# A change to a kernel

A Trainium2 kernel in raw Bass. Each change is traced through the code before it is run; then its result is given, and at the end why.

## The inputs

The reference program's inputs, by name, type and shape:

~~~text
L0_attn_x: float32 [4, 2048, 512]
L0_attn_norm_w: float32 [512]
L0_attn_in_proj_w: float32 [2320, 512]
L0_attn_conv_w: float32 [1280, 4]
L0_attn_conv_b: float32 [1280]
L0_attn_dt_bias: float32 [16]
L0_attn_A_log: float32 [16]
L0_attn_D: float32 [16]
L0_attn_gnorm_w: float32 [1024]
L0_attn_out_proj_w: float32 [512, 1024]
L0_ffn_w_router: float32 [512, 64]
L0_ffn_b_router: float32 [64]
L0_ffn_we_gate: float32 [64, 512, 256]
L0_ffn_we_up: float32 [64, 512, 256]
L0_ffn_we_down: float32 [64, 256, 512]
L0_ffn_ws_gate: float32 [512, 256]
L0_ffn_ws_up: float32 [512, 256]
L0_ffn_ws_down: float32 [256, 512]
L0_c: float32 [4, 512]
L0_wmod: float32 [512, 3072]
~~~

## The kernel

This version passes the check below. Parts that the changes do not touch are left out, as marked.

~~~python
import concourse.bass as bass
from concourse import mybir
from contextlib import ExitStack
FP32 = mybir.dt.float32
FP32R = mybir.dt.float32r
I32 = mybir.dt.int32
U32 = mybir.dt.uint32
ALU = mybir.AluOpType
ACT = mybir.ActivationFunctionType
AX = mybir.AxisListType
P = 128
BATCH, SEQ, DM = 4, 2048, 512
TOKENS = BATCH * SEQ
NCH = TOKENS // P
CPB = SEQ // P
KD = DM // P
DI = 1024
KI = DI // P
NH, HD = 16, 64
NE = 10
TAPS = 4
DIN = 2 * DI + 2 * P + NH
EXPERTS, TOPK, FF = 64, 8, 256
GROUPS, TOPG = 8, 4
KF = FF // P
WPE = KD * 2 * FF + KF * DM
LN_EPS = 1e-5
ROUTED_SCALE = 2.5
PAIR = 2 * P
NPAIR = TOKENS * TOPK // PAIR + EXPERTS
NBLK = 2 * NPAIR
# ... lines 32 to 37 left out
def at_least(eng, sem, value):
    if isinstance(value, int) and value <= 0:
        return
    eng.wait_ge(sem, value)
class Order:
    def __init__(self, eng, sem, per):
        self.eng, self.sem, self.per = eng, sem, per
    def begin(self, chunk):
        self.base, self.n = chunk * self.per, 0
    def mark(self, ins):
        ins.then_inc(self.sem, 1)
        self.n += 1
        return self.n
    def wait(self, n=None):
        self.eng.wait_ge(self.sem, self.base + (self.n if n is None else n))
    def wait_apart(self, passed):
        wait_apart(self.eng, self.sem, self.base + self.n, passed)
    def end(self):
        assert self.n == self.per, (self.n, self.per)
def program(nc, x, c_t, w_mod, w_in, conv_w, conv_b, dt_bias, a_log, d_skip, norm_w, gnorm_w,
            w_out, w_router, b_router, w_experts, w_shared, out):
    mod_dram = nc.dram_tensor("mod_dram", (BATCH, 6 * DM), FP32, kind="Internal").ap()
    x1_dram = nc.dram_tensor("x1_dram", (TOKENS, DM), FP32, kind="Internal").ap()
    h2_dram = nc.dram_tensor("h2_dram", (TOKENS, DM), FP32, kind="Internal").ap()
    list_dram = nc.dram_tensor("list_dram", (LIST, 1), FP32, kind="Internal").ap()
    y_dram = nc.dram_tensor("y_dram", (NBLK * P, DM), FP32, kind="Internal").ap()
    with ExitStack() as top:
# ... lines 65 to 70 left out
        bank = [top.enter_context(nc.psum_tensor(f"bank{i}", [P, 1024], FP32)) for i in range(4)]
        def half(i):
            return bank[i // 2][:, (i % 2) * 512:(i % 2) * 512 + 512]
# ... lines 74 to 93 left out
def mixer(nc, top, sem, tile, bank, half, env):
# ... lines 95 to 101 left out
    with ExitStack() as ph:
# ... lines 103 to 107 left out
        conv_w = sb("conv_w", [P, NE, TAPS])
        conv_b = sb("conv_b", [P, NE])
        dt_bias = sb("dt_bias", [P, NH])
        a_neg = sb("a_neg", [P, NH])
        d_skip = sb("d_skip", [P, NH])
        norm_w = sb("norm_w", [P, KD])
        gnorm_w = sb("gnorm_w", [P, KI])
        w_router = sb("w_router", [P, KD, EXPERTS])
# ... lines 116 to 118 left out
        raw = sb("raw", [P, 2, NE, TAPS - 1 + P])
        state = sb("state", [P, DI])
# ... lines 121 to 129 left out
        with ExitStack() as st:
# ... lines 131 to 146 left out
            with nc.Block() as block:
# ... lines 148 to 195 left out
                def _(act):
# ... lines 197 to 205 left out
                    for k in range(KI):
                        nc.scalar.activation(w_out[:, k, :], w_out[:, k, :], ACT.Copy,
                                             scale=gnorm_w[:, k:k + 1]).then_inc(s_act_set, 1)
# ... lines 209 to 219 left out
                def _(dve):
# ... lines 221 to 235 left out
                    for m in range(6):
# ... lines 237 to 245 left out
                        else:
# ... lines 247 to 255 left out
                            nc.vector.tensor_tensor(row, mod_abs[:], mod_sign[:], ALU.mult).then_inc(s_mod, 1)
# ... lines 257 to 262 stand in the diff
        st1 = sb("st1", [P, 6])
# ... lines 264 to 269 left out
        junk = sb("junk", [P, DI], mybir.dt.bfloat16)
# ... lines 271 to 275 left out
        xn_t = sb("xn_t", [P, KD, P])
        acc = sb("acc", [P, NE, P])
        xbc = sb("xbc", [P, 2, NE, P])
        gz = sb("gz", [P, DI])
        sp_x = sb("sp_x", [P, NH])
        sp_a = sb("sp_a", [P, NH])
        sp_u = sb("sp_u", [P, NH])
        sp_r = sb("sp_r", [P, NH])
        sp_s = sb("sp_s", [P, NH])
        sp_q = sb("sp_q", [P, NH])
        sp_p = sb("sp_p", [P, NH])
# ... lines 287 to 289 left out
        xt = sb("xt", [P, DI])
# ... lines 291 to 293 left out
        eacs = sb("eacs", [P, 3 * NH])
        etk = sb("etk", [P, NH])
        x1s = sb("x1s", [P, DI])
        x2s = sb("x2s", [P, DI])
        lm = sb("lm", [P, NH * P])
        tmp_s = sb("tmp_s", [P, DI])
        y = sb("y", [P, DI])
        ssq2 = sb("ssq2", [P, 1])
# ... lines 302 to 304 left out
        x1 = sb("x1", [P, 2, DM])
# ... lines 306 to 308 left out
        rs2 = sb("rs2", [P, 1])
        nm2 = sb("nm2", [P, 1])
        hn2 = sb("hn2", [P, DM])
        h2 = sb("h2", [P, 2, DM])
        h2_t = sb("h2_t", [P, KD, P])
        trt = sb("trt", [P, EXPERTS])
# ... lines 315 to 337 left out
        x1_st = [sem("x1_st0"), sem("x1_st1")]
# ... lines 339 to 345 stand in the diff
                 "hn2_done h2_half h2_done h2T_ps h2T_sb rt_ps rt_th sc_done picked_done rank_ps rank_done pos_done "
                 "dve_sp ln1_var ln1_rs ln2_var ln2_rs rr_var r2_var dve_e dve_f dve_b dve_t1 dve_t2 dve_l").split()
        S = {n: sem(n) for n in names}
# ... lines 349 to 366 left out
        def heads(t, n=NH, w=HD):
            return t.rearrange("p (h w) -> p h w", h=n)
        def per_head(t, w=HD):
            return t.unsqueeze(2).to_broadcast([P, t.shape[1], w])
# ... lines 371 to 381 left out
        with nc.Block() as block:
# ... lines 383 to 401 left out
            def _(pool):
                def step(e, f, c, t, q, p):
                    if t is not None:
# ... lines 405 to 408 left out
                        nc.gpsimd.tensor_scalar(nm2[:], mv2[:, 0:1], rs2[:], -1.0, ALU.mult, ALU.mult).then_inc(S["ln2_stat"], 1)
# ... lines 410 to 412 left out
                        nc.gpsimd.tensor_tensor(h2[:, 1 - p, :], hn2[:], modrow(SC_B, t), ALU.mult).then_inc(S["h2_half"], 1)
                        pool.wait_ge(S["h2_half"], t + 1)
                        nc.gpsimd.tensor_tensor(h2[:, 1 - p, :], h2[:, 1 - p, :], modrow(SH_B, t), ALU.add).then_inc(S["h2_done"], 1)
                    if e is not None:
                        pool.wait_ge(S["ln1_var"], e + 1)
                        at_least(pool, S["hn_done"], e)
# ... lines 419 to 424 stand in the diff
                        pool.wait_ge(S["h_half"], e + 1)
                        nc.gpsimd.tensor_tensor(h[:], h[:], modrow(SH_A, e), ALU.add).then_inc(S["h_done"], 1)
                        wait_apart(pool, S["ssq_done"], e + 1, passed)
# ... lines 428 to 433 stand in the diff
                            pool.indirect_dma_start(
# ... lines 435 to 451 stand in the diff
                        at_least(pool, S["yn_done"], c)
                        nc.gpsimd.tensor_tensor(r2[:], r2e[:], minus_half[:], ALU.pow).then_inc(S["r2_done"], 1)
# ... lines 454 to 462 left out
                    pool.wait_ge(list_st[p], 16 * TOPK * NCH // 2)
# ... lines 464 to 473 stand in the diff
                        at_least(act, S["yadd_done"], c)
                        nc.scalar.copy(xt[:], bank[1][:]).then_inc(S["xt_sb"], 1)
                        act.wait_ge(S["small_sb"], c + 1)
                        at_least(act, S["yoff_sb"], c)
                        at_least(act, S["x2s_done"], c)
# ... lines 479 to 496 stand in the diff
                        nc.scalar.activation(junk[:, 0:DM], h[:], ACT.Square, accum_out=ssq[:]).then_inc(S["ssq_done"], 1)
                    if f is not None:
                        act.wait_ge(S["carry"], f + 1)
                        for g in range(3):
                            act.wait_ge(S["xbc_ps"], 3 * f + g + 1)
# ... lines 502 to 507 stand in the diff
                        nc.scalar.activation(xr[:], h[:], ACT.Copy, scale=rr[:]).then_inc(S["xr_done"], 1)
                    if t is not None:
# ... lines 510 to 534 stand in the diff
                        act.wait_ge(S["r2_done"], c + 1)
                        nc.scalar.activation(y[:], y[:], ACT.Copy, scale=r2[:]).then_inc(S["yn_done"], 1)
                        act.wait_ge(S["yT_ps"], c + 1)
                        at_least(act, S["out_ps"], c)
                        nc.scalar.copy(y_t[:].rearrange("p k t -> p (k t)"), bank[2][:]).then_inc(S["yT_sb"], 1)
                steps(act, step)
            @block.tensor
            def _(pe):
                def step(e, f, c, t, q, p):
                    if c is not None:
# ... lines 545 to 551 left out
                        pe.wait_ge(S["dt_done"], c + 1)
                        nc.tensor.matmul(half(4)[:, 0:P], xbc[:, p, 8, :], xbc[:, p, 9, :], start=True, stop=True)
                        nc.tensor.transpose(half(4)[:, P:2 * P], xbc[:, p, 8, :], ident[:])
# ... lines 555 to 561 stand in the diff
                            dst = bank[3] if j == 0 else bank[1]
                            for i in range(8):
                                hh = 8 * j + i
                                last = nc.tensor.matmul(dst[:, i * P:(i + 1) * P], dta[:, hh:hh + 1].to_broadcast([P, P]),
# ... lines 566 to 594 left out
                    if c is not None:
                        pe.wait_ge(S["seg_done"], 2 * c + 1)
                        at_least(pe, S["state_done"], c)
                        for j in range(2):
# ... lines 599 to 607 stand in the diff
                                                    x2s[:, j * 512:(j + 1) * 512], start=True, stop=True)
                        last.then_inc(S["states_ps"], 1)
                        pe.wait_ge(S["x1s_done"], c + 1)
                        pe.wait_ge(S["m_done"], 2 * c + 2)
                        for hh in range(NH):
# ... lines 613 to 626 stand in the diff
                            if j == 1:
                                pe.wait_ge(S["dt_raw"], f + 1)
                            for k in range(KD):
                                last = nc.tensor.matmul(half(j), xn_t[:, k, :], w_in[:, k, j * 512:(j + 1) * 512],
                                                        start=(k == 0), stop=(k == KD - 1))
                            last.then_inc(S["z_ps"], 1)
# ... lines 633 to 644 left out
                    if c is not None:
                        pe.wait_ge(S["yT_sb"], c + 1)
                        pe.wait_ge(S["yoff_sb"], c + 1)
# ... lines 648 to 651 left out
            @block.vector
# ... lines 653 to 664 stand in the diff
                        tt(gm[:], half(4)[:, 0:P], tri[:], ALU.mult)
                        at_least(dve, S["exps"], c)
                        back.mark(nc.vector.tensor_copy(acs[:, 0:2 * NH], half(4)[:, 2 * P:2 * P + 2 * NH]))
                        back.wait()
                        tt(acs[:, 2 * NH:3 * NH], acs[:, NH:2 * NH], acs[:, 0:NH], ALU.subtract).then_inc(S["small_sb"], 1)
# ... lines 670 to 683 left out
                    if c is not None:
# ... lines 685 to 699 left out
                        tt(heads(x1s[:]), heads(xt[:]), per_head(dt[:]), ALU.mult).then_inc(S["x1s_done"], 1)
                    if c is not None:
                        for j in range(2):
                            dve.wait_ge(S["l_exp"], 2 * c + j + 1)
                            tt(heads(lm[:, j * DI:(j + 1) * DI], 8, P), heads(lm[:, j * DI:(j + 1) * DI], 8, P),
# ... lines 705 to 727 stand in the diff
                        at_least(dve, S["yT_ps"], c)
                        tt(heads(y[:]), heads(bank[3][:]), per_head(eacs[:, 0:NH]), ALU.mult).then_inc(S["yoff_sb"], 1)
                        dve.wait_ge(S["states_ps"], c + 1)
                        dve.wait_ge(S["tmps_done"], c + 1)
                        tt(state[:], tmp_s[:], bank[2][:], ALU.add).then_inc(S["state_done"], 1)
# ... lines 733 to 736 left out
                    if c is not None:
                        dve.wait_ge(S["ydiag_ps"], c + 1)
                        dve.wait_ge(S["yoff_sb"], c + 1)
                        back.mark(tt(y[:], y[:], bank[1][:], ALU.add))
                        back.wait()
                        dve.wait_ge(S["xd_done"], c + 1)
                        tt(y[:], y[:], xt[:], ALU.add).then_inc(S["yadd_done"], 1)
# ... lines 744 to 786 stand in the diff
# ... lines 787 to 789 left out
                        route.mark(tt(ohs[:], oh[:], sc[:].unsqueeze(1).to_broadcast([P, TOPK, EXPERTS]), ALU.mult))
                        route.wait()
# ... lines 792 to 816 stand in the diff
                        place.mark(nc.vector.tensor_reduce(wsum[:], wk[:], AX.X, ALU.add))
                        place.wait()
                        place.mark(ts(winv[:], wsum[:], 1e-20, None, ALU.add))
                        place.wait()
                        place.mark(nc.vector.reciprocal(winv[:], winv[:]))
# ... lines 822 to 828 stand in the diff
                        ts(sp_r[:], sp_x[:], 0.0, None, ALU.max).then_inc(S["dve_sp"], 1)
                        dve.wait_ge(S["dve_sp"], 2 * f + 1)
                        stt(out=dt[:], in0=sp_m[:], scalar=2.0, in1=sp_r[:], op0=ALU.mult, op1=ALU.add).then_inc(S["dve_sp"], 1)
# ... lines 832 to 870 left out
def tables(nc, top, sem, tile, bank, half, env):
    ident, tri, tri_strict, ones, count = (env[k] for k in ("ident", "tri", "tri_strict", "ones", "count"))
    E = EXPERTS
    idx = tile(top, "idx", [P, LCOLS], I32)
    tab_e = tile(top, "tab_e", [1, NPAIR], I32)
    tab_col = tile(top, "tab_col", [1, NPAIR], I32)
    tab_end = tile(top, "tab_end", [1, E], I32)
# ... lines 878 to 964 left out
def experts(nc, top, sem, tile, bank, half, env, tab):
    ident, h2_dram, y_dram, w_d = env["ident"], env["h2_dram"], env["y_dram"], env["w_experts"]
    SLOTS, WSLOTS = 4, 3
    passed = env["sems"]["passed"]
    idx, tab_e, tab_col, tab_end = tab["idx"], tab["tab_e"], tab["tab_col"], tab["tab_end"]
    iota_e, base, out_rows = env["iota_e"], tab["base"], tab["rows"]
    top_e, top_r = (env[k][:].rearrange("p n k -> p (n k)") for k in ("top_e", "top_r"))
    with ExitStack() as st:
# ... lines 973 to 975 left out
        w_hi = sb("w_hi", [P, 2, WPE], FP32R)
        w_lo = sb("w_lo", [P, 2, WPE], FP32R)
        w_flat = w[:].rearrange("p s n -> p (s n)")
# ... lines 979 to 985 left out
        h_hi = sb("h_hi", [P, 2, KF * P], FP32R)
        h_lo = sb("h_lo", [P, 2, KF * P], FP32R)
# ... lines 988 to 990 left out
        y_st = [sem(f"y_st{i}") for i in range(SLOTS)]
# ... lines 992 to 994 left out
        S = {n: sem("e_" + n) for n in names}
        def entry(t, i):
            return t[0:1, i:i + 1] if isinstance(i, int) else t[0:1, bass.ds(i, 1)]
        def steps(eng, step):
# ... lines 999 to 1003 left out
            for b in range(NBLK - SLOTS, NBLK + 2):
# ... lines 1005 to 1016 stand in the diff
                last = nc.tensor.matmul(acc, a, b, start=(i == 0), stop=(i == len(terms) - 1))
            return last
        with nc.Block() as block:
            @block.sync
# ... lines 1021 to 1027 stand in the diff
                    sp.wait_ge(w_in[k], 16 * (e // WSLOTS + 1))
# ... lines 1029 to 1057 left out
            def _(pe):
                def step(b, q):
                    nxt, prev = b + 1, b - 1
# ... lines 1061 to 1067 left out
                    if valid(prev):
                        r = (q + 1) % 2
                        pe.wait_ge(S["h_done"], prev + 1)
                        at_least(pe, S["hT_lo"], prev - 1)
                        for k in range(KF):
                            last = nc.tensor.transpose(half(4 + r)[:, k * P:(k + 1) * P], h[:, r, k * P:(k + 1) * P], ident[:])
# ... lines 1074 to 1080 stand in the diff
                                       [lambda k, t=t: t[:, r, k * P:(k + 1) * P] for t in (x_hi, x_lo)],
                                       [lambda k, t=t: t[:, pair, k * 2 * FF:(k + 1) * 2 * FF] for t in (w_hi, w_lo)],
# ... lines 1083 to 1088 stand in the diff
                        split_products(half(6 + r),
                                       [lambda k, t=t: t[:, r, k * P:(k + 1) * P] for t in (h_hi, h_lo)],
                                       [lambda k, t=t: t[:, pair, down + k * DM:down + (k + 1) * DM] for t in (w_hi, w_lo)],
                                       KF).then_inc(S["y_ps"], 1)
                steps(pe, step)
            @block.scalar
            def _(act):
                def step(b, q):
                    ahead, nxt, prev, old = b + 2, b + 1, b - 1, b - 2
                    if valid(nxt):
                        r = (q + 1) % 2
# ... lines 1100 to 1118 stand in the diff
                        at_least(act, S["silu"], b - 1)
                        nc.scalar.activation(th[:, r, :], half(2 + r)[:, 0:FF], ACT.Tanh, scale=0.5).then_inc(S["gu_th"], 1)
                    if valid(prev):
                        r = (q - 1) % SLOTS
# ... lines 1123 to 1133 stand in the diff
            @block.vector
            def _(dve):
# ... lines 1136 to 1147 stand in the diff
                        nc.vector.tensor_tensor(x_lo[:, r, :], half(r), x_hi[:, r, :].bitcast(FP32), ALU.subtract).then_inc(S["xT_lo"], 1)
# ... lines 1149 to 1165 stand in the diff
                        nc.vector.tensor_tensor(out_rows[:, at], first[:], top_r[:, at], ALU.add)
# ... lines 1167 to 1169 left out
                                                       op0=ALU.add, op1=ALU.mult).then_inc(S["silu"], 1)
# ... lines 1171 to 1176 stand in the diff
    x1_dram, h2_dram, y_dram, out = env["x1_dram"], env["h2_dram"], env["y_dram"], env["out"]
    passed = env["sems"]["passed"]
    SLOTS = 4
    with ExitStack() as st:
# ... lines 1181 to 1185 left out
        x1 = sb("x1_c", [P, 2, DM])
# ... lines 1187 to 1193 left out
        acc = sb("acc_c", [P, SLOTS, DM])
# ... lines 1195 to 1203 left out
        S = {n: sem("c_" + n) for n in names}
# ... lines 1205 to 1218 left out
        def valid(t):
            return not isinstance(t, int) or 0 <= t < NCH
        with nc.Block() as block:
            @block.sync
            def _(sp):
                def step(t, q):
                    nxt, prev, old = t + 1, t - 1, t - 3
# ... lines 1226 to 1405 left out
~~~

## The check

Each version is built for the chip and then run in the instruction-level simulator with its race detector on. The run must end, and the outputs must be finite and agree with the reference within bounds. A version can fail by a data race, a semaphore race, a deadlock, NaN or inf, wrong values, a read of memory that it has not written, or a refusal by the build. The simulator fills memory that was never written with NaN and refuses most reads of bytes that still belong to an earlier tile. The race detector takes semaphore waits and drains, with what follows from them, as order. Queue order serves between TensorE's matmuls and transposes, except in the row-tile case below; on another engine it does not order a compute instruction's write after an earlier compute instruction's read, whatever the distance. It also counts as data races, when nothing orders them, two engines on one PSUM bank and 32-partition quadrant, reads included; two matmuls from different row tiles of one tiling mode into one bank and quadrant; and two Pool instructions in which different Q7 cores both read or both write the same 16 partitions, the cores being counted from each operand's start partition. A wait on an engine's compute instruction covers its earlier compute instructions. Most reads of SBUF or PSUM bytes last written under another tensor's name are refused, padding included.

## Change 1, to the kernel above

~~~diff
--- before.py
+++ after.py
@@ -257,6 +257,7 @@
                             n += 6
                     dve.wait_ge(s_mod, n)
                     nc.vector.tensor_copy(mod_abs[:, 0:1], mod_row[:, 0, 0:1]).then_inc(s_setup, 1)
+        RT = 3 * P
         passed = sem("passed")
         SH_A, SC_A, G_A, SH_B, SC_B = range(5)
         xin = sb("xin", [P, 2, DM])
@@ -339,7 +340,7 @@
         h2_st = [sem("h2_st0"), sem("h2_st1")]
         list_st = [sem("list_st0"), sem("list_st1")]
         names = ("ln1_stat hn_done h_half h_done ssq_done rr_done xr_done xg_half xg_done "
-                 "xnT_ps xnT_sb xbc_ps raw_sb carry conv_done conv_th xbc_done dt_raw dt_abs dt_u dt_done "
+                 "xnT_ps xnT_sb xbc_ps raw_sb carry tap0 conv_done conv_th xbc_done dt_raw dt_abs dt_u dt_done "
                  "z_ps z_th gz_done xtok_ps xt_sb small_ps small_sb exps btok_sb etk_done rows_ps seg_done "
                  "l_exp m_done x1s_done x2s_done tmps_done xd_done yoff_ps yoff_sb states_ps state_done "
                  "ydiag_ps yadd_done y_done ssq2_done r2_done yn_done yT_ps yT_sb out_ps x1_done ln2_stat "
@@ -419,6 +420,13 @@
                         nc.gpsimd.tensor_tensor(rs1[:], ve1[:], minus_half[:], ALU.pow).then_inc(S["ln1_rs"], 1)
                         wait_apart(pool, S["ln1_rs"], e + 1, passed)
                         nc.gpsimd.tensor_scalar(nm1[:], mv1[:, 0:1], rs1[:], -1.0, ALU.mult, ALU.mult).then_inc(S["ln1_stat"], 1)
+                    if c is not None:
+                        pool.wait_ge(S["x1s_done"], c + 1)
+                        pool.wait_ge(S["exps"], c + 1)
+                        at_least(pool, S["states_ps"], c)
+                        nc.gpsimd.tensor_tensor(heads(x2s[:]), heads(x1s[:]), per_head(eacs[:, 2 * NH:3 * NH]),
+                                                ALU.mult).then_inc(S["x2s_done"], 1)
+                    if e is not None:
                         pool.wait_ge(S["hn_done"], e + 1)
                         at_least(pool, S["xr_done"], e)
                         nc.gpsimd.tensor_tensor(h[:], hn[:], modrow(SC_A, e), ALU.mult).then_inc(S["h_half"], 1)
@@ -428,6 +436,13 @@
                         nc.gpsimd.tensor_scalar(rre[:], ssq[:], DM * LN_EPS, None, ALU.add).then_inc(S["rr_var"], 1)
                         pool.wait_ge(S["rr_var"], e + 1)
                         nc.gpsimd.tensor_tensor(rr[:], rre[:], minus_half[:], ALU.pow).then_inc(S["rr_done"], 1)
+                    if c is not None:
+                        pool.wait_ge(S["etk_done"], c + 1)
+                        at_least(pool, S["state_done"], c)
+                        nc.gpsimd.tensor_tensor(heads(tmp_s[:]), heads(state[:]), per_head(etk[:]),
+                                                ALU.mult).then_inc(S["tmps_done"], 1)
+                        nc.gpsimd.tensor_tensor(heads(xt[:]), heads(xt[:]), per_head(d_skip[:]),
+                                                ALU.mult).then_inc(S["xd_done"], 1)
                     if q is not None:
                         wait_apart(pool, S["pos_done"], q + 1, passed)
                         for k in range(TOPK):
@@ -435,17 +450,6 @@
                                 list_dram, bass.IndirectOffsetOnAxis(ap=pos[:, p, k:k + 1], axis=0),
                                 tok_id[:, p:p + 1], None).then_inc(list_st[p], 16)
                     if c is not None:
-                        pool.wait_ge(S["x1s_done"], c + 1)
-                        pool.wait_ge(S["exps"], c + 1)
-                        at_least(pool, S["states_ps"], c)
-                        nc.gpsimd.tensor_tensor(heads(x2s[:]), heads(x1s[:]), per_head(eacs[:, 2 * NH:3 * NH]),
-                                                ALU.mult).then_inc(S["x2s_done"], 1)
-                        pool.wait_ge(S["etk_done"], c + 1)
-                        at_least(pool, S["state_done"], c)
-                        nc.gpsimd.tensor_tensor(heads(tmp_s[:]), heads(state[:]), per_head(etk[:]),
-                                                ALU.mult).then_inc(S["tmps_done"], 1)
-                        nc.gpsimd.tensor_tensor(heads(xt[:]), heads(xt[:]), per_head(d_skip[:]),
-                                                ALU.mult).then_inc(S["xd_done"], 1)
                         wait_apart(pool, S["ssq2_done"], c + 1, passed)
                         nc.gpsimd.tensor_scalar(r2e[:], ssq2[:], 4 * DI * LN_EPS, None, ALU.add).then_inc(S["r2_var"], 1)
                         pool.wait_ge(S["r2_var"], c + 1)
@@ -464,10 +468,6 @@
             @block.scalar
             def _(act):
                 def step(e, f, c, t, q, p):
-                    if t is not None:
-                        act.wait_ge(S["ln2_stat"], t + 1)
-                        at_least(act, S["h2_done"], t)
-                        nc.scalar.activation(hn2[:], x1[:, 1 - p, :], ACT.Identity, bias=nm2[:], scale=rs2[:]).then_inc(S["hn2_done"], 1)
                     if c is not None:
                         act.wait_ge(S["xtok_ps"], c + 1)
                         at_least(act, S["x1s_done"], c)
@@ -479,18 +479,22 @@
                         nc.scalar.activation(eacs[:], acs[:], ACT.Exp).then_inc(S["exps"], 1)
                         at_least(act, S["states_ps"], c)
                         nc.scalar.activation(btok[:], half(4)[:, P:2 * P], ACT.Copy, scale=col(ends, c)).then_inc(S["btok_sb"], 1)
+                    if f is not None:
+                        act.wait_ge(S["xnT_ps"], f + 1)
+                        at_least(act, S["z_ps"], 2 * f)
+                        nc.scalar.copy(xn_t[:].rearrange("p k t -> p (k t)"), half(0)).then_inc(S["xnT_sb"], 1)
+                    if t is not None:
+                        act.wait_ge(S["ln2_stat"], t + 1)
+                        at_least(act, S["h2_done"], t)
+                        nc.scalar.activation(hn2[:], x1[:, 1 - p, :], ACT.Identity, bias=nm2[:], scale=rs2[:]).then_inc(S["hn2_done"], 1)
+                    if c is not None:
+                        for j in range(2):
+                            act.wait_ge(S["seg_done"], 2 * c + j + 1)
+                            nc.scalar.activation(lm[:, j * DI:(j + 1) * DI], lm[:, j * DI:(j + 1) * DI], ACT.Exp).then_inc(S["l_exp"], 1)
                     if e is not None:
                         act.wait_ge(S["ln1_stat"], e + 1)
                         at_least(act, S["h_done"], e)
                         nc.scalar.activation(hn[:], xin[:, p, :], ACT.Identity, bias=nm1[:], scale=rs1[:]).then_inc(S["hn_done"], 1)
-                    if f is not None:
-                        act.wait_ge(S["xnT_ps"], f + 1)
-                        at_least(act, S["z_ps"], 2 * f)
-                        nc.scalar.copy(xn_t[:].rearrange("p k t -> p (k t)"), half(0)).then_inc(S["xnT_sb"], 1)
-                    if c is not None:
-                        for j in range(2):
-                            act.wait_ge(S["seg_done"], 2 * c + j + 1)
-                            nc.scalar.activation(lm[:, j * DI:(j + 1) * DI], lm[:, j * DI:(j + 1) * DI], ACT.Exp).then_inc(S["l_exp"], 1)
                     if e is not None:
                         act.wait_ge(S["h_done"], e + 1)
                         at_least(act, S["rr_done"], e)
@@ -502,6 +506,13 @@
                             n = (4, 4, 2)[g]
                             nc.scalar.copy(raw[:, 1 - p, 4 * g:4 * g + n, TAPS - 1:],
                                            half(1 - g % 2)[:, 0:n * P].rearrange("p (n t) -> p n t", n=n)).then_inc(S["raw_sb"], 1)
+                            if g != 1:
+                                act.wait_ge(S["raw_sb"], 3 * f + g + 1)
+                                at_least(act, S["xbc_done"], f)
+                                for i in range(4) if g == 0 else range(4, NE):
+                                    last = nc.scalar.activation(acc[:, i, :], raw[:, 1 - p, i, 0:P], ACT.Identity,
+                                                                bias=conv_b[:, i:i + 1], scale=conv_w[:, i, 0:1])
+                                last.then_inc(S["tap0"], 1)
                     if e is not None:
                         act.wait_ge(S["rr_done"], e + 1)
                         at_least(act, S["xnT_ps"], e)
@@ -510,25 +521,24 @@
                         act.wait_ge(S["h2T_ps"], t + 1)
                         at_least(act, S["rt_ps"], t)
                         nc.scalar.copy(h2_t[:].rearrange("p k t -> p (k t)"), half(5)).then_inc(S["h2T_sb"], 1)
+                    if t is not None:
+                        act.wait_ge(S["rt_ps"], t + 1)
+                        at_least(act, S["sc_done"], t)
+                        nc.scalar.activation(trt[:], half(4)[:, RT:RT + EXPERTS], ACT.Tanh, scale=0.5).then_inc(S["rt_th"], 1)
                     if f is not None:
+                        act.wait_ge(S["dt_abs"], f + 1)
+                        nc.scalar.activation(sp_u[:], sp_a[:], ACT.Exp, scale=-1.0).then_inc(S["dt_u"], 1)
                         act.wait_ge(S["conv_done"], f + 1)
                         at_least(act, S["yoff_ps"], f - 1)
                         nc.scalar.activation(xbc[:, 1 - p, :, :], acc[:], ACT.Tanh).then_inc(S["conv_th"], 1)
-                    if t is not None:
-                        act.wait_ge(S["rt_ps"], t + 1)
-                        at_least(act, S["sc_done"], t)
-                        nc.scalar.activation(trt[:], half(6)[:, 0:EXPERTS], ACT.Tanh, scale=0.5).then_inc(S["rt_th"], 1)
+                    if c is not None:
+                        act.wait_ge(S["y_done"], c + 1)
+                        at_least(act, S["r2_done"], c)
+                        nc.scalar.activation(junk[:], y[:], ACT.Square, accum_out=ssq2[:]).then_inc(S["ssq2_done"], 1)
                     if f is not None:
                         act.wait_ge(S["z_ps"], 2 * f + 1)
                         at_least(act, S["y_done"], f)
                         nc.scalar.activation(gz[:, 0:512], half(0), ACT.Tanh, scale=0.5).then_inc(S["z_th"], 1)
-                    if c is not None:
-                        act.wait_ge(S["y_done"], c + 1)
-                        at_least(act, S["r2_done"], c)
-                        nc.scalar.activation(junk[:], y[:], ACT.Square, accum_out=ssq2[:]).then_inc(S["ssq2_done"], 1)
-                    if f is not None:
-                        act.wait_ge(S["dt_abs"], f + 1)
-                        nc.scalar.activation(sp_u[:], sp_a[:], ACT.Exp, scale=-1.0).then_inc(S["dt_u"], 1)
                         act.wait_ge(S["z_ps"], 2 * f + 2)
                         nc.scalar.activation(gz[:, 512:1024], half(1), ACT.Tanh, scale=0.5).then_inc(S["z_th"], 1)
                     if c is not None:
@@ -555,7 +565,6 @@
                         nc.tensor.matmul(half(4)[:, 2 * P:2 * P + NH], tri[:], dta[:], start=True, stop=True)
                         nc.tensor.matmul(half(4)[:, 2 * P + NH:2 * P + 2 * NH], ones[:], dta[:], start=True, stop=True).then_inc(S["small_ps"], 1)
                         at_least(pe, S["x1_done"], c)
-                        at_least(pe, S["rt_th"], c - 1)
                         for j in range(2):
                             if j == 1:
                                 pe.wait_ge(S["xt_sb"], c + 1)
@@ -599,9 +608,17 @@
                             last = nc.tensor.matmul(bank[3][:, j * 512:(j + 1) * 512], xbc[:, p, 9, :],
                                                     state[:, j * 512:(j + 1) * 512], start=True, stop=True)
                         last.then_inc(S["yoff_ps"], 1)
+                    if t is not None:
+                        pe.wait_ge(S["h2T_sb"], t + 1)
+                        for k in range(KD):
+                            last = nc.tensor.matmul(half(4)[:, RT:RT + EXPERTS], h2_t[:, k, :], w_router[:, k, :],
+                                                    start=(k == 0), stop=(k == KD - 1))
+                        last.then_inc(S["rt_ps"], 1)
+                    if c is not None:
                         pe.wait_ge(S["btok_sb"], c + 1)
                         pe.wait_ge(S["small_sb"], c + 1)
-                        at_least(pe, S["h2T_sb"], c)
+                        if t is not None:
+                            pe.wait_ge(S["rt_th"], t + 1)
                         pe.wait_ge(S["x2s_done"], c + 1)
                         for j in range(2):
                             last = nc.tensor.matmul(bank[2][:, j * 512:(j + 1) * 512], btok[:],
@@ -613,14 +630,6 @@
                             last = nc.tensor.matmul(bank[1][:, hh * HD:(hh + 1) * HD], lm[:, hh * P:(hh + 1) * P],
                                                     x1s[:, hh * HD:(hh + 1) * HD], start=True, stop=True)
                         last.then_inc(S["ydiag_ps"], 1)
-                    if t is not None:
-                        pe.wait_ge(S["h2T_sb"], t + 1)
-                        if c is not None:
-                            pe.wait_ge(S["yoff_sb"], c + 1)
-                        for k in range(KD):
-                            last = nc.tensor.matmul(half(6)[:, 0:EXPERTS], h2_t[:, k, :], w_router[:, k, :],
-                                                    start=(k == 0), stop=(k == KD - 1))
-                        last.then_inc(S["rt_ps"], 1)
                     if f is not None:
                         for j in range(2):
                             pe.wait_ge(S["raw_sb"], 3 * f + 2 + j)
@@ -653,12 +662,37 @@
             def _(dve):
                 early = Order(dve, S["dve_e"], 2)
                 softplus = Order(dve, S["dve_f"], 11)
-                conv = Order(dve, S["dve_l"], 2 * TAPS - 1)
+                conv = Order(dve, S["dve_l"], 4 * (TAPS - 1) - 1)
                 back = Order(dve, S["dve_b"], 5)
                 route = Order(dve, S["dve_t1"], 15)
                 place = Order(dve, S["dve_t2"], 5)
                 tt, ts, stt = nc.vector.tensor_tensor, nc.vector.tensor_scalar, nc.vector.scalar_tensor_tensor
+                SERIES, SERIES_IN_ROUTE = 11, 9
+                def softplus_series(f, n):
+                    if f is None:
+                        return
+                    if n == 0:
+                        dve.wait_ge(S["dt_u"], f + 1)
+                        done = ts(sp_r[:], sp_u[:], 2.0, None, ALU.add)
+                    else:
+                        softplus.wait()
+                    if n == 1:
+                        done = nc.vector.reciprocal(sp_r[:], sp_r[:])
+                    elif n == 2:
+                        done = tt(sp_s[:], sp_u[:], sp_r[:], ALU.mult)
+                    elif n == 3:
+                        done = tt(sp_q[:], sp_s[:], sp_s[:], ALU.mult)
+                    elif n == 4:
+                        done = ts(sp_p[:], sp_q[:], 1.0 / 15, 1.0 / 13, ALU.mult, ALU.add)
+                    elif n == 5:
+                        done = tt(sp_p[:], sp_p[:], sp_q[:], ALU.mult)
+                    elif n > 5:
+                        done = stt(out=sp_p[:], in0=sp_p[:], scalar=1.0 / (11, 9, 7, 5, 3)[n - 6], in1=sp_q[:],
+                                   op0=ALU.add, op1=ALU.mult)
+                    softplus.mark(done)
                 def step(e, f, c, t, q, p):
+                    def series(n):
+                        softplus_series(f, n)
                     if c is not None:
                         back.begin(c)
                         dve.wait_ge(S["small_ps"], c + 1)
@@ -705,23 +739,27 @@
                                gm[:].unsqueeze(1).to_broadcast([P, 8, P]), ALU.mult).then_inc(S["m_done"], 1)
                     if f is not None:
                         conv.begin(f)
-                        dve.wait_ge(S["raw_sb"], 3 * f + 3)
-                        dve.wait_ge(S["carry"], f + 1)
-                        for k in range(TAPS):
-                            for hf in range(2):
-                                if k:
-                                    conv.wait(2 * (k - 1) + hf + 1)
-                                for i in range(5 * hf, 5 * hf + 5):
-                                    src = raw[:, 1 - p, i, k:k + P]
-                                    if k == 0:
-                                        last = ts(acc[:, i, :], src, conv_w[:, i, 0:1], conv_b[:, i:i + 1], ALU.mult, ALU.add)
+                        for g in range(2):
+                            dve.wait_ge(S["raw_sb"], 3 * f + (1, 3)[g])
+                            dve.wait_ge(S["tap0"], 2 * f + g + 1)
+                            cuts = ((0, 2, 4), (4, 7, NE))[g]
+                            for k in range(1, TAPS):
+                                for hf in range(2):
+                                    if k > 1:
+                                        conv.wait(2 * (TAPS - 1) * g + 2 * (k - 2) + hf + 1)
+                                    for i in range(cuts[hf], cuts[hf + 1]):
+                                        last = stt(out=acc[:, i, :], in0=raw[:, 1 - p, i, k:k + P], scalar=conv_w[:, i, k:k + 1],
+                                                   in1=acc[:, i, :], op0=ALU.mult, op1=ALU.add)
+                                    if (g, k, hf) == (1, TAPS - 1, 1):
+                                        last.then_inc(S["conv_done"], 1)
                                     else:
-                                        last = stt(out=acc[:, i, :], in0=src, scalar=conv_w[:, i, k:k + 1],
-                                                   in1=acc[:, i, :], op0=ALU.mult, op1=ALU.add)
-                                if (k, hf) == (TAPS - 1, 1):
-                                    last.then_inc(S["conv_done"], 1)
-                                else:
-                                    conv.mark(last)
+                                        conv.mark(last)
+                            if g == 0:
+                                softplus.begin(f)
+                                dve.wait_ge(S["xbc_ps"], 3 * f + 3)
+                                tt(sp_x[:], half(1)[:, 2 * P:2 * P + NH], dt_bias[:], ALU.add).then_inc(S["dt_raw"], 1)
+                                dve.wait_ge(S["dt_raw"], f + 1)
+                                stt(out=sp_a[:], in0=sp_x[:], scalar=-1.0, in1=sp_x[:], op0=ALU.mult, op1=ALU.max).then_inc(S["dt_abs"], 1)
                         conv.end()
                     if c is not None:
                         dve.wait_ge(S["yoff_ps"], c + 1)
@@ -744,43 +782,46 @@
                         dve.wait_ge(S["yadd_done"], c + 1)
                         dve.wait_ge(S["gz_done"], 2 * c + 2)
                         tt(y[:], y[:], gz[:], ALU.mult).then_inc(S["y_done"], 1)
-                    if f is not None:
-                        softplus.begin(f)
-                        dve.wait_ge(S["xbc_ps"], 3 * f + 3)
-                        tt(sp_x[:], half(1)[:, 2 * P:2 * P + NH], dt_bias[:], ALU.add).then_inc(S["dt_raw"], 1)
-                        dve.wait_ge(S["dt_raw"], f + 1)
-                        stt(out=sp_a[:], in0=sp_x[:], scalar=-1.0, in1=sp_x[:], op0=ALU.mult, op1=ALU.max).then_inc(S["dt_abs"], 1)
                     if t is not None:
                         route.begin(t)
                         dve.wait_ge(S["rt_th"], t + 1)
                         ts(sc[:], trt[:], 0.5, 0.5, ALU.mult, ALU.add).then_inc(S["sc_done"], 1)
                         dve.wait_ge(S["sc_done"], t + 1)
                         route.mark(tt(swb[:], sc[:], b_router[:], ALU.add))
+                        series(0)
                         route.wait_apart(passed)
                         for g in range(GROUPS):
                             last = nc.vector.max(out=g8[:, g, :], in_=swb[:, 8 * g:8 * g + 8])
                         route.mark(last)
                         route.wait()
                         route.mark(tt(gs[:], g8[:, :, 0], g8[:, :, 1], ALU.add))
+                        series(1)
                         route.wait_apart(passed)
                         route.mark(nc.vector.max(out=gmax[:], in_=gs[:]))
+                        series(2)
                         route.wait_apart(passed)
                         route.mark(nc.vector.max_index(out=gidx[:], in_max=gmax[:], in_values=gs[:]))
+                        series(3)
                         route.wait()
                         route.mark(nc.vector.tensor_copy(gidf[:], gidx[:]))
+                        series(4)
                         route.wait()
                         route.mark(tt(gcmp[:], iota_e[:, 0:GROUPS].unsqueeze(2).to_broadcast([P, GROUPS, TOPG]),
                                       gidf[:, 0:TOPG].unsqueeze(1).to_broadcast([P, GROUPS, TOPG]), ALU.is_equal))
                         route.wait()
                         route.mark(nc.vector.tensor_reduce(gmask[:], gcmp[:], AX.X, ALU.max))
+                        series(5)
                         route.wait()
                         route.mark(tt(heads(ms[:], GROUPS, 8), heads(swb[:], GROUPS, 8), per_head(gmask[:], 8), ALU.mult))
                         route.wait_apart(passed)
                         route.mark(nc.vector.max(out=emax[:], in_=ms[:]))
+                        series(6)
                         route.wait_apart(passed)
                         route.mark(nc.vector.max_index(out=eidx[:], in_max=emax[:], in_values=ms[:]))
+                        series(7)
                         route.wait()
                         route.mark(nc.vector.tensor_copy(eidf[:], eidx[:]))
+                        series(8)
                         route.wait()
                         route.mark(tt(oh[:], iota_e[:].unsqueeze(1).to_broadcast([P, TOPK, EXPERTS]),
                                       eidf[:].unsqueeze(2).to_broadcast([P, TOPK, EXPERTS]), ALU.is_equal))
@@ -792,25 +833,8 @@
                         route.mark(nc.vector.tensor_reduce(wk[:], ohs[:], AX.X, ALU.add))
                         route.end()
                     if f is not None:
-                        dve.wait_ge(S["dt_u"], f + 1)
-                        softplus.mark(ts(sp_r[:], sp_u[:], 2.0, None, ALU.add))
-                        softplus.wait()
-                        softplus.mark(nc.vector.reciprocal(sp_r[:], sp_r[:]))
-                        softplus.wait()
-                        softplus.mark(tt(sp_s[:], sp_u[:], sp_r[:], ALU.mult))
-                        softplus.wait()
-                        softplus.mark(tt(sp_q[:], sp_s[:], sp_s[:], ALU.mult))
-                        softplus.wait()
-                        softplus.mark(ts(sp_p[:], sp_q[:], 1.0 / 15, 1.0 / 13, ALU.mult, ALU.add))
-                        softplus.wait()
-                        src = sp_p
-                        softplus.mark(tt(sp_p[:], sp_p[:], sp_q[:], ALU.mult))
-                        softplus.wait()
-                        for i, d in enumerate((11, 9, 7)):
-                            softplus.mark(stt(out=sp_p[:], in0=sp_p[:], scalar=1.0 / d, in1=sp_q[:], op0=ALU.add, op1=ALU.mult))
-                            softplus.wait()
-                        softplus.mark(stt(out=sp_p[:], in0=sp_p[:], scalar=1.0 / 5, in1=sp_q[:], op0=ALU.add, op1=ALU.mult))
-                        softplus.wait()
+                        for n in range(0 if t is None else SERIES_IN_ROUTE, SERIES):
+                            series(n)
                     if t is not None:
                         place.begin(t)
                         route.wait(15)
@@ -822,7 +846,6 @@
                         place.wait()
                         ts(topk_at(top_w, t), wk[:], winv[:], 0.5 * ROUTED_SCALE, ALU.mult, ALU.mult)
                     if f is not None:
-                        softplus.mark(stt(out=sp_p[:], in0=sp_p[:], scalar=1.0 / 3, in1=sp_q[:], op0=ALU.add, op1=ALU.mult))
                         softplus.wait()
                         softplus.end()
                         stt(out=sp_m[:], in0=sp_p[:], scalar=1.0, in1=sp_s[:], op0=ALU.add, op1=ALU.mult)
@@ -1005,12 +1028,12 @@
                 step(b, b % SLOTS)
         def valid(b):
             return not isinstance(b, int) or 0 <= b < NBLK
-        def split_part(q):
-            return slice((q % 2) * (WPE // 2), (q % 2 + 1) * (WPE // 2))
-        def raw_part(eng, ahead, q):
-            i = ahead // 2
-            e = eng.value_load(entry(tab_e, i), min_val=0, max_val=EXPERTS - 1)
-            return w_flat[:, bass.ds(e % WSLOTS * WPE + split_part(q).start, WPE // 2)], e
+        PART = WPE // 4
+        def split_parts(eng, ahead, q):
+            e = eng.value_load(entry(tab_e, ahead // 2), min_val=0, max_val=EXPERTS - 1)
+            slot = e % WSLOTS * WPE
+            starts = [(q % 2 * 2 + i) * PART for i in range(2)]
+            return [(w_flat[:, bass.ds(slot + at, PART)], slice(at, at + PART)) for at in starts], e
         def split_products(acc, lhs, rhs, n):
             terms = [(a, b) for k in range(n) for a, b in ((lhs[0](k), rhs[0](k)), (lhs[0](k), rhs[1](k)), (lhs[1](k), rhs[0](k)))]
             for i, (a, b) in enumerate(terms):
@@ -1021,7 +1044,7 @@
             def _(sp):
                 def load(e, k):
                     if not (isinstance(e, int) and e < WSLOTS):
-                        sp.wait_ge(S["split_lo"], sp.value_load(entry(tab_end, e - WSLOTS), min_val=1, max_val=NPAIR) * 2)
+                        sp.wait_ge(S["split_lo"], sp.value_load(entry(tab_end, e - WSLOTS), min_val=1, max_val=NPAIR) * 4)
                     src = w_d[e, :, :] if isinstance(e, int) else w_d[bass.ds(e, 1), :, :].rearrange("a p n -> (a p) n")
                     sp.dma_start(w[:, k, :], src).then_inc(w_in[k], 16)
                 def publish(e, k):
@@ -1074,7 +1097,7 @@
                         last.then_inc(S["hT_ps"], 1)
                     if valid(b):
                         r, pair = q % 2, (q // 2) % 2
-                        pe.wait_ge(S["split_lo"], b - q % 2 + 2)
+                        pe.wait_ge(S["split_lo"], (b - q % 2) * 2 + 3)
                         pe.wait_ge(S["xT_lo"], b + 1)
                         at_least(pe, S["h_done"], b - 1)
                         split_products(half(2 + r),
@@ -1083,6 +1106,7 @@
                                        KD).then_inc(S["gu_ps"], 1)
                     if valid(prev):
                         r, pair = (q + 1) % 2, ((q - 1) // 2) % 2
+                        pe.wait_ge(S["split_lo"], (prev - (q - 1) % 2) * 2 + 4)
                         pe.wait_ge(S["hT_lo"], prev + 1)
                         at_least(pe, S["y_sb"], prev - 1)
                         down = KD * 2 * FF
@@ -1100,19 +1124,26 @@
                         act.wait_ge(S["xT_ps"], nxt + 1)
                         at_least(act, S["gu_ps"], nxt - 1)
                         nc.scalar.copy(x_hi[:, r, :], half(r)).then_inc(S["xT_hi"], 1)
+                    if valid(ahead):
+                        parts, e = split_parts(act, ahead, q)
                     if valid(prev):
                         r = (q + 1) % 2
                         act.wait_ge(S["hT_ps"], prev + 1)
                         at_least(act, S["y_ps"], prev - 1)
                         nc.scalar.copy(h_hi[:, r, :], half(4 + r)[:, 0:KF * P]).then_inc(S["hT_hi"], 1)
                     if valid(ahead):
-                        raw, e = raw_part(act, ahead, q)
                         act.wait_ge(S["w_ready"], e + 1)
                         if q % 2 == 0:
                             at_least(act, S["gu_ps"], ahead - 2)
                         else:
                             at_least(act, S["y_ps"], ahead - 3)
-                        nc.scalar.copy(w_hi[:, (q // 2 + 1) % 2, split_part(q)], raw).then_inc(S["split_hi"], 1)
+                        for raw, part in parts:
+                            nc.scalar.copy(w_hi[:, (q // 2 + 1) % 2, part], raw).then_inc(S["split_hi"], 1)
+                    if valid(old):
+                        r = (q - 2) % SLOTS
+                        act.wait_ge(S["y_sb"], old + 1)
+                        dst = y_dram[old * P:(old + 1) * P, :] if isinstance(old, int) else y_dram[bass.ds(old * P, P), :]
+                        act.dma_start(dst, y[:, r, :]).then_inc(y_st[r], 16)
                     if valid(b):
                         r = q % 2
                         act.wait_ge(S["gu_ps"], b + 1)
@@ -1123,11 +1154,6 @@
                         act.wait_ge(S["y_ps"], prev + 1)
                         at_least(act, y_st[r], 16 * (prev // SLOTS))
                         nc.scalar.copy(y[:, r, :], half(6 + r % 2)).then_inc(S["y_sb"], 1)
-                    if valid(old):
-                        r = (q - 2) % SLOTS
-                        act.wait_ge(S["y_sb"], old + 1)
-                        dst = y_dram[old * P:(old + 1) * P, :] if isinstance(old, int) else y_dram[bass.ds(old * P, P), :]
-                        act.dma_start(dst, y[:, r, :]).then_inc(y_st[r], 16)
                 steps(act, step)
                 for q in range(SLOTS):
                     act.wait_ge(y_st[q], 16 * NBLK // SLOTS)
@@ -1136,12 +1162,25 @@
                 found = Order(dve, S["row_own"], 2)
                 def step(b, q):
                     ahead, nxt, prev = b + 2, b + 1, b - 1
+                    def split(i):
+                        raw, part = parts[i]
+                        pair = (q // 2 + 1) % 2
+                        dve.wait_ge(S["split_hi"], 2 * ahead + i + 1)
+                        nc.vector.tensor_tensor(w_lo[:, pair, part], raw, w_hi[:, pair, part].bitcast(FP32),
+                                                ALU.subtract).then_inc(S["split_lo"], 1)
+                    if valid(ahead):
+                        parts, e = split_parts(dve, ahead, q)
                     if valid(b):
                         i = b * (NCH * TOPK) // NBLK
                         at = slice(i, i + 1) if isinstance(b, int) else bass.ds(i, 1)
                         found.begin(b)
                         found.mark(nc.vector.scalar_tensor_tensor(out=pick[:], in0=iota_e[:], scalar=top_e[:, at], in1=base[:],
                                                                   op0=ALU.is_equal, op1=ALU.mult))
+                    if valid(prev):
+                        r = (q + 1) % 2
+                        dve.wait_ge(S["hT_hi"], prev + 1)
+                        nc.vector.tensor_tensor(h_lo[:, r, :], half(4 + r)[:, 0:KF * P], h_hi[:, r, :].bitcast(FP32),
+                                                ALU.subtract).then_inc(S["hT_lo"], 1)
                     if valid(nxt):
                         r = (q + 1) % 2
                         dve.wait_ge(S["xT_hi"], nxt + 1)
@@ -1149,17 +1188,8 @@
                     if valid(b):
                         found.wait()
                         found.mark(nc.vector.tensor_reduce(first[:], pick[:], AX.X, ALU.add))
-                    if valid(prev):
-                        r = (q + 1) % 2
-                        dve.wait_ge(S["hT_hi"], prev + 1)
-                        nc.vector.tensor_tensor(h_lo[:, r, :], half(4 + r)[:, 0:KF * P], h_hi[:, r, :].bitcast(FP32),
-                                                ALU.subtract).then_inc(S["hT_lo"], 1)
                     if valid(ahead):
-                        raw, e = raw_part(dve, ahead, q)
-                        dve.wait_ge(S["split_hi"], ahead + 1)
-                        pair, part = (q // 2 + 1) % 2, split_part(q)
-                        nc.vector.tensor_tensor(w_lo[:, pair, part], raw, w_hi[:, pair, part].bitcast(FP32),
-                                                ALU.subtract).then_inc(S["split_lo"], 1)
+                        split(0)
                     if valid(b):
                         found.wait()
                         found.end()
@@ -1171,6 +1201,8 @@
                         dve.wait_ge(S["silu"], b + 1)
                         at_least(dve, S["hT_ps"], b - 1)
                         nc.vector.tensor_tensor(h[:, r, :], hs[:, r, :], half(2 + r)[:, FF:2 * FF], ALU.mult).then_inc(S["h_done"], 1)
+                    if valid(ahead):
+                        split(1)
                 steps(dve, step)
 def combine(nc, top, sem, tile, bank, half, env, tab):
     ident, mod_dram, top_w, rows = env["ident"], env["mod_dram"], env["top_w"], tab["rows"]
~~~

### Trace

1. Hunks in order.
- `RT = 384`: column offset in half(4); new semaphore `tap0`.
- Pool: `x2s`, `tmp_s`, `xt` products move earlier in the step, with their waits.
- ACT: `xn_t` copy, `hn2`, `lm` exps, `hn` reordered; tap 0 of the convolution moves to ACT (`acc`, `raw`, `tap0`); `trt` reads half(4)[:, 384:448]; `sp_u`, `ssq2`, `gz` reordered.
- PE: `rt_th` wait removed; router matmul moves to half(4), between `yoff_ps` and `states_ps`; `h2T_sb` wait replaced by `rt_th`.
- DVE: `conv` count 11; convolution in two groups; `sp_x`/`sp_a` move into group 0 (half(1)); softplus series interleaved with routing.
- Experts: weight split in quarters (`split_hi`, `split_lo` doubled); `y` store and `h_lo` moved earlier.

2. Counts. `conv`: 2×3×2 = 12 groups, one goes to `conv_done`, 11 marks; 4·3−1 = 11. For g=1, k=2, hf=0 the wait is 7, the mark of (g=1,k=1,hf=0). Softplus: n = 0..10 gives 11 marks whether t is None or not (0..8 in route, 9..10 after). The assertions hold.

3. ACT tap 0 writes `acc[:, 0:4]` after `raw_sb ≥ 3f+1` and `xbc_done ≥ f`. Its last earlier readers are the Tanh of f−1 and whatever produces `xbc_done`; that line is left out. For g=2 the wait `3f+3` covers copies 1 and 2, so rows 4..9 are written. The carry columns are covered by `act.wait_ge(S["carry"], f + 1)`; DVE lost its own `carry` wait but inherits it through `tap0`. Pointer `scale` and `bias` are legal on ACT. Closed.

4. The moved `sp_x` read of half(1). ACT copies `half(1 - g % 2)`: g=0 half(1), g=1 half(0), g=2 half(1), columns 0:256. DVE reads `half(1)[:, 2 * P:2 * P + NH]`, columns 256:272, the same 2 KiB bank, all 128 partitions. The Trainium skill, "PSUM — Partial Sum Buffer", states that a ScalarE read and a VectorE read of one bank and quadrant collide even on disjoint columns, and the detector counts this.

5. Old order: `dve.wait_ge(S["raw_sb"], 3 * f + 3)` came at the start of the convolution, long before `sp_x`, so the third ACT copy was complete. New order for f=0, g=0: DVE waits `raw_sb ≥ 1`, `tap0 ≥ 1`, own `conv` marks, then `xbc_ps ≥ 3`, and reads half(1). `tap0 = 1` comes from ACT instructions issued before the g=1 copy. The wait `raw_sb ≥ 3` comes only at g=1, after `sp_x`.

6. Does an earlier DVE wait cover the third copy? Earlier in the step DVE waits on ACT through `l_exp` at 2c+2, which ACT issues before the raw copies. `xbc_ps ≥ 3f+3` is a PE increment; those matmuls write half(1) for g=2 and must precede the third copy, since that copy waits on the same count. The DVE lines left out (670 to 699) precede the g=0 group; a wait there on the third copy is not visible, and in the old code it would have made the printed `raw_sb` wait redundant.

7. The other direction: does ACT's third copy wait for `sp_x`? Its waits are `xbc_ps ≥ 3f+3`, and earlier, among others, `seg_done`, `raw_sb`, `xbc_done ≥ f`, `h_done`, `rr_done`, `carry`. `h_done` comes from Pool after `x2s`, which waits `x1s_done ≥ c+1`; DVE issues `x1s` before the convolution. `dt_raw` is awaited only by PE and DVE; `dt_abs` is awaited by ACT after the copies. Both readers are released by `xbc_ps ≥ 3f+3` and nothing orders them: a cross-engine conflict on half(1), on every f from 0.

8. `sp_x`/`sp_a` overwrite: readers of f−1 are DVE's `sp_a` instruction and `sp_r` max, followed by `dve_sp` waits, and ACT's `sp_u`, covered through DVE's `dt_u` wait. Ordered.

9. Cycle check, PE/ACT/DVE. PE router waits `h2T_sb`; ACT issues that after the raw copies and `xr`. The `xbc_ps` matmuls lie in lines 566 to 594, left out, before the router as far as the printed order goes. ACT's `xr` needs `rr_done` from Pool, which needs `ssq_done`, `h_done`, `hn_done`, and before these `x2s` (`x1s_done`, `exps`), all early. ACT `trt` precedes `conv_done`, so `rt_th` does not depend on the convolution. PE states wait `rt_th`, `x2s_done`; DVE waits `states_ps` after the convolution; `tmps_done` follows `rr_done` on Pool. ACT's later `hn2` needs Pool `ln2_stat`, first in Pool's step; Pool's `h2` then waits on it and does not block `xnT_ps` visibly. ACT `y_done` wait precedes `z_th`; DVE's `y` needs `gz_done ≥ 2c+2`, with c the previous f, already met. No cycle appears in the printed lines.

10. Router in half(4). ACT `btok` read precedes `h2T_sb` on ACT, so that wait covers it. DVE reads `gm`, `acs` come before `seg_done` if that line follows them on DVE; PE waits `seg_done ≥ 2c+1` just before. The next step's half(4) matmuls follow PE's `rt_th` wait when c and t are both present. When c is None at the tail no half(4) matmuls follow except another router, whose `h2T_sb` follows the previous `trt` on ACT. `start=True` clears bits only, and the other groups are single matmuls. Holds.

11. Pool `xt` scaling: write after DVE's read is covered by Pool's earlier `x1s_done` wait. `tmp_s` keeps its waits.

12. Experts. WPE = 2048 + 1024 = 3072, PART = 768. Gate/up occupies 0:2048, within parts 0..2 (0:2304). For b=0 the wait is 3: blocks 0 and 1 give increments 1..4, the third is part 2. Down needs 4: prev=0, q=1 gives 0·2+4; prev=1, q=2 gives (1−1)·2+4. Correct. `split(1)` for ahead=b+2 waits only `split_hi`, issued before `gu_th` on ACT. At b=2, PE needs `split_lo ≥ 7`: `split(0)` of ahead=3, in DVE step 1, met. ACT overwrite at odd q, parts 2 and 3, waits `y_ps ≥ ahead−3`, unchanged in effect. The store waits `y_sb ≥ old+1`, produced the step before. `tab_end × 4` matches four increments per pair.

13. Weighing. Counts and operands give no visible build refusal, and no deadlock is found. The unordered ACT and DVE reads of half(1) in steps 4 to 7 arise on every schedule at the first f, inside the mixer, before any experts code runs. The version is expected to fail with a data race on that PSUM bank.

Verdict before the run: it fails with a data race (chance of passing: 5 in 100).

### Result

The version failed with a data race.

~~~text
PsumBankConflict: PSUM bank conflict (core 0): Activation READ(bank0) and the earlier DVE READ(bank0) both use PSUM bank 1, partitions 0-31, and nothing orders them: the earlier instruction is DVE instruction #46 and engine Activation is only synchronized with DVE instructions through #33.
Prior Instruction I-3016 : DVE TensorTensor wait:S[xbc_ps]>=3 out=[dt.float32@sp_x_set:[[16, 128], [1, 16]]] in=[dt.float32@bank0_set+768:[[1024, 128], [1, 16]], dt.float32@dt_bias_set:[[16, 128], [1, 16]]] op=AluOpType.add  update:S[dt_raw]++1
Current Instruction I-1035 : ACT TensorCopy wait:S[xbc_ps]>=3 out=[dt.float32@raw_set+1051:[[2620, 128], [131, 2], [1, 128]]] in=[dt.float32@bank0_set+512:[[1024, 128], [1, 256]]]  update:S[raw_sb]++1
~~~

## Trying a fix

Steps 4 to 7 found this fault. DVE #46 is the `sp_x` read at `bank0_set+768`, Activation the third raw copy at `bank0_set+512`: both wait only on `xbc_ps` 3, in PSUM bank 1. A repair must put DVE's read after that copy.

~~~diff
--- before.py
+++ after.py
@@ -758,4 +758,5 @@
                                 softplus.begin(f)
                                 dve.wait_ge(S["xbc_ps"], 3 * f + 3)
+                                dve.wait_ge(S["raw_sb"], 3 * f + 3)
                                 tt(sp_x[:], half(1)[:, 2 * P:2 * P + NH], dt_bias[:], ALU.add).then_inc(S["dt_raw"], 1)
                                 dve.wait_ge(S["dt_raw"], f + 1)
~~~

`raw_sb` at 3f+3 is the completion of the third copy, so `sp_x` follows it; PE's `dt_raw` wait still keeps the second z product off half(1). In the printed lines ACT reaches that copy without `dt_raw`, `dt_abs` or `conv_done`, so no cycle arises. No count changes. The remaining risk is a second fault, in the router's move to half(4) or the quartered weight split, that the first one hid. Chance of passing: 83 in 100.

The patched version passed the check.

The run confirms the cause: with `raw_sb ≥ 3 * f + 3` ahead of the add, the check passes and no second fault shows; the patched version was not run on a chip. The patch cures the fault. It gives up only the overlap of `sp_x` and `sp_a` with the third copy. Moving that block behind group 1's own `raw_sb` wait would serve too. Nor must the add come after the copy, as was written before the run: in the printed lines, an ACT wait for `dt_raw ≥ f + 1` ahead of the third copy would order the pair the other way round. Neither alternative was run. The other hunks passed together, none tested alone.

## Why change 1 failed

The rule: two engines may not access one PSUM bank and quadrant unordered, even as reads of disjoint columns. The check applies it, and the Trainium skill, "PSUM — Partial Sum Buffer", agrees: on trn2 the pair raises a collision error and readers mostly get wrong data, so a chip is at risk whenever the reads overlap in time. Before the change, the convolution's opening `raw_sb` wait protected the add.

The trace in hindsight. Steps 4, 5 and 7 decided it, and they hold. The result settles the doubt of step 6 for f = 0, the case reported: no left-out VectorE line that ran before the add waits on the third copy. Step 3 (`xbc_done`), step 9 (the `xbc_ps` matmuls) and step 10 (`seg_done` following the `gm` and `acs` reads) rested on left-out lines. The failing run stopped at the first conflict and could not test them; the patched version ran to the end with those lines as the change left them, and the check reported neither a deadlock nor a conflict there. That agrees with these steps without showing the left-out lines. The trace named no second fault, and none appeared; its experts counts in step 12 stand unchanged in the patched version.

To carry over. When a PSUM read is moved earlier on its engine, list the waits it now precedes and check that order remains, in one direction or the other, between it and every other engine's access, read or write, to the same bank and quadrant. A wait on the producing matmul alone releases both readers together.
